# Tidy-up of the fused S4D, attention and FFN kernel: constant order, the `Step` weight-slot helpers, and the semaphore thresholds of the layer-norm jobs on four engines

A Trainium2 kernel in raw Bass, reviewed for correctness before it was run.

## The reference

~~~python
import numpy as np
import jax
import jax.numpy as jnp
def _softmax(x, axis=-1):
    return jax.nn.softmax(x, axis=axis)
def _gelu(x):
    return jax.nn.gelu(x, approximate=True)
def _silu(x):
    return jax.nn.silu(x)
def _sigmoid(x):
    return jax.nn.sigmoid(x)
def _layernorm(x, axis=-1, eps=1e-05):
    m = jnp.mean(x, axis=axis, keepdims=True)
    v = jnp.var(x, axis=axis, keepdims=True)
    return (x - m) / jnp.sqrt(v + eps)
def _scatter_add(tgt, idx, src, axis=0):
    return tgt.at[idx].add(src)
def _segment_sum(src, seg, n):
    return jax.ops.segment_sum(src, seg, n)
kernel_name = 'mk_vit_tower_d1_tok_img4096_r4_60071d'
def setup_inputs(seed: int=0):
    np.random.seed(seed)
    _w = jnp.asarray
    def _rec_inputs():
        import jax
        import jax.numpy as jnp
        _rk = jax.random.key(seed)
        x = -0.00348982 + 0.707501 * jax.random.normal(jax.random.fold_in(_rk, 1), (16, 128, 64, 2), jnp.float32)
        return x
    x = _rec_inputs()
    def _L0_tok_setup():
        import jax, jax.numpy as jnp
        import numpy as np
        H, N, S, CH, LEN = (128, 64, 128, 1, 1024)
        def _s4d_kernel(log_dt, C, B, inv_A_real, A_imag, L):
            dt = jnp.exp(log_dt)
            Cc = C[..., 0] + 1j * C[..., 1]
            Bc = B[..., 0] + 1j * B[..., 1]
            A = -jnp.exp(inv_A_real) + 1j * A_imag
            rep = H // A.shape[0]
            A = jnp.tile(A, (rep, 1))
            Bc = jnp.tile(Bc, (rep, 1))
            dtA = A * dt[:, None]
            Cc = Bc[None, :, :] * Cc
            Cc = Cc * (jnp.exp(dtA) - 1.0) / A
            ell = jnp.arange(L, dtype=jnp.float32)
            V = jnp.exp(dtA[:, :, None] * ell)
            K = 2.0 * jnp.einsum('chn,hnl->chl', Cc, V).real
            return K.astype(jnp.float32)
        key = jax.random.key(seed)
        k1, k2 = jax.random.split(key, 2)
        log_dt = jax.random.uniform(k1, (H,), minval=float(np.log(0.001)), maxval=float(np.log(0.1))).astype(jnp.float32)
        inv_A_real = jnp.full((S, N), float(np.log(0.5)), dtype=jnp.float32)
        A_imag = jnp.tile((np.pi * jnp.arange(N, dtype=jnp.float32))[None, :], (S, 1))
        B = jnp.stack([jnp.ones((S, N), jnp.float32), jnp.zeros((S, N), jnp.float32)], axis=-1)
        C = (jax.random.normal(k2, (CH, H, N, 2)) * 0.5 ** 0.5).astype(jnp.float32)
        return {'log_dt': log_dt, 'C': C, 'B': B, 'inv_A_real': inv_A_real, 'A_imag': A_imag, 'L': LEN}
    _L0_tok_all = _L0_tok_setup()
    _L0_tok_in = {k: v for k, v in _L0_tok_all.items() if k in ('log_dt', 'B', 'inv_A_real', 'A_imag')}
    del _L0_tok_all
    def _L0_attn_setup():
        import jax, jax.numpy as jnp
        import numpy as np
        import math
        B, S, D = (1, 512, 1024)
        H, KV, HD = (32, 8, 128)
        GROUPS = H // KV
        SYS_LEN, IMG_LEN = (35, 144)
        ENH, SUP = (1.5, 0.5)
        ROPE_BASE = 10000.0
        def _rope_cos_sin(seq_len, dtype):
            inv_freq = 1.0 / ROPE_BASE ** (jnp.arange(0, HD, 2, dtype=jnp.float32) / HD)
            pos = jnp.arange(seq_len, dtype=jnp.float32)
            freqs = pos[:, None] * inv_freq[None, :]
            emb = jnp.concatenate([freqs, freqs], axis=-1)
            return (jnp.cos(emb).astype(dtype), jnp.sin(emb).astype(dtype))
        def _rotate_half(x):
            x1, x2 = (x[..., :HD // 2], x[..., HD // 2:])
            return jnp.concatenate([-x2, x1], axis=-1)
        key = jax.random.key(seed)
        ks = jax.random.split(key, 5)
        scale = 0.02
        return {'hidden_states': jax.random.normal(ks[0], (B, S, D), dtype=jnp.float32), 'wq': jax.random.normal(ks[1], (H * HD, D), dtype=jnp.float32) * scale, 'wk': jax.random.normal(ks[2], (KV * HD, D), dtype=jnp.float32) * scale, 'wv': jax.random.normal(ks[3], (KV * HD, D), dtype=jnp.float32) * scale, 'wo': jax.random.normal(ks[4], (D, H * HD), dtype=jnp.float32) * scale}
    _L0_attn_all = _L0_attn_setup()
    _L0_attn_in = {k: v for k, v in _L0_attn_all.items() if k in ('wq', 'wk', 'wv', 'wo')}
    del _L0_attn_all
    def _L0_ffn_setup():
        import jax, jax.numpy as jnp
        import numpy as np
        key = jax.random.key(seed)
        k = jax.random.split(key, 6)
        x = jax.random.normal(k[0], (4, 512, 1024), jnp.float32)
        W = jax.random.normal(k[1], (1024, 1024), jnp.float32) * 0.02
        bias = jax.random.normal(k[2], (1024,), jnp.float32) * 0.02
        A = jax.random.normal(k[3], (16, 16, 1024), jnp.float32) * 0.02
        Bf = jax.random.normal(k[4], (16, 1024, 16), jnp.float32) * 0.02
        coeffs = jax.random.uniform(k[5], (16,), jnp.float32)
        scales = jnp.full((16,), 0.5, jnp.float32)
        return {'x': x, 'W': W, 'bias': bias, 'A': A, 'Bf': Bf, 'coeffs': coeffs, 'scales': scales}
    _L0_ffn_all = _L0_ffn_setup()
    _L0_ffn_in = {k: v for k, v in _L0_ffn_all.items() if k in ('W', 'bias', 'A', 'Bf', 'coeffs', 'scales')}
    del _L0_ffn_all
    return {'x': x, 'L0_tok_log_dt': _L0_tok_in['log_dt'], 'L0_tok_B': _L0_tok_in['B'], 'L0_tok_inv_A_real': _L0_tok_in['inv_A_real'], 'L0_tok_A_imag': _L0_tok_in['A_imag'], 'L0_attn_wq': _L0_attn_in['wq'], 'L0_attn_wk': _L0_attn_in['wk'], 'L0_attn_wv': _L0_attn_in['wv'], 'L0_attn_wo': _L0_attn_in['wo'], 'L0_ffn_W': _L0_ffn_in['W'], 'L0_ffn_bias': _L0_ffn_in['bias'], 'L0_ffn_A': _L0_ffn_in['A'], 'L0_ffn_Bf': _L0_ffn_in['Bf'], 'L0_ffn_coeffs': _L0_ffn_in['coeffs'], 'L0_ffn_scales': _L0_ffn_in['scales']}
def reference(x, L0_tok_log_dt, L0_tok_B, L0_tok_inv_A_real, L0_tok_A_imag, L0_attn_wq, L0_attn_wk, L0_attn_wv, L0_attn_wo, L0_ffn_W, L0_ffn_bias, L0_ffn_A, L0_ffn_Bf, L0_ffn_coeffs, L0_ffn_scales):
    import jax
    import jax.numpy as jnp
    def _L0_tok_ref(log_dt, C, B, inv_A_real, A_imag, L):
        import jax, jax.numpy as jnp
        import numpy as np
        H, N, S, CH, LEN = (128, 64, 128, 1, 1024)
        def _s4d_kernel(log_dt, C, B, inv_A_real, A_imag, L):
            dt = jnp.exp(log_dt)
            Cc = C[..., 0] + 1j * C[..., 1]
            Bc = B[..., 0] + 1j * B[..., 1]
            A = -jnp.exp(inv_A_real) + 1j * A_imag
            rep = H // A.shape[0]
            A = jnp.tile(A, (rep, 1))
            Bc = jnp.tile(Bc, (rep, 1))
            dtA = A * dt[:, None]
            Cc = Bc[None, :, :] * Cc
            Cc = Cc * (jnp.exp(dtA) - 1.0) / A
            ell = jnp.arange(L, dtype=jnp.float32)
            V = jnp.exp(dtA[:, :, None] * ell)
            K = 2.0 * jnp.einsum('chn,hnl->chl', Cc, V).real
            return K.astype(jnp.float32)
        return _s4d_kernel(log_dt, C, B, inv_A_real, A_imag, L)
    def _L0_attn_ref(hidden_states, wq, wk, wv, wo):
        import jax, jax.numpy as jnp
        import numpy as np
        import math
        B, S, D = (1, 512, 1024)
        H, KV, HD = (32, 8, 128)
        GROUPS = H // KV
        SYS_LEN, IMG_LEN = (35, 144)
        ENH, SUP = (1.5, 0.5)
        ROPE_BASE = 10000.0
        def _rope_cos_sin(seq_len, dtype):
            inv_freq = 1.0 / ROPE_BASE ** (jnp.arange(0, HD, 2, dtype=jnp.float32) / HD)
            pos = jnp.arange(seq_len, dtype=jnp.float32)
            freqs = pos[:, None] * inv_freq[None, :]
            emb = jnp.concatenate([freqs, freqs], axis=-1)
            return (jnp.cos(emb).astype(dtype), jnp.sin(emb).astype(dtype))
        def _rotate_half(x):
            x1, x2 = (x[..., :HD // 2], x[..., HD // 2:])
            return jnp.concatenate([-x2, x1], axis=-1)
        bsz, q_len, _ = hidden_states.shape
        dt = hidden_states.dtype
        q = (hidden_states @ wq.T).reshape(bsz, q_len, H, HD).transpose(0, 2, 1, 3)
        k = (hidden_states @ wk.T).reshape(bsz, q_len, KV, HD).transpose(0, 2, 1, 3)
        v = (hidden_states @ wv.T).reshape(bsz, q_len, KV, HD).transpose(0, 2, 1, 3)
        cos, sin = _rope_cos_sin(q_len, dt)
        q = q * cos + _rotate_half(q) * sin
        k = k * cos + _rotate_half(k) * sin
        k = jnp.repeat(k, GROUPS, axis=1)
        v = jnp.repeat(v, GROUPS, axis=1)
        scores = jnp.einsum('bhqd,bhkd->bhqk', q, k) / math.sqrt(HD)
        kpos = jnp.arange(q_len)
        key_scale = jnp.where(kpos < SYS_LEN, SUP, jnp.where(kpos < SYS_LEN + IMG_LEN, ENH, 1.0)).astype(dt)
        qpos = jnp.arange(q_len)
        row_sel = (qpos >= SYS_LEN + IMG_LEN)[:, None]
        scale = jnp.where(row_sel, key_scale[None, :], jnp.ones((), dt))
        scores = scores * scale
        causal = jnp.where(qpos[:, None] >= kpos[None, :], 0.0, jnp.finfo(jnp.float32).min)
        scores = scores + causal.astype(dt)
        probs = jax.nn.softmax(scores.astype(jnp.float32), axis=-1).astype(dt)
        attn = jnp.einsum('bhqk,bhkd->bhqd', probs, v)
        attn = attn.transpose(0, 2, 1, 3).reshape(bsz, q_len, H * HD)
        return attn @ wo.T
    def _L0_ffn_ref(x, W, bias, A, Bf, coeffs, scales):
        import jax, jax.numpy as jnp
        import numpy as np
        out = jnp.einsum('bsd,od->bso', x, W) + bias
        xa = jnp.einsum('bsd,erd->ebsr', x, A)
        w = coeffs * scales
        upd = jnp.einsum('ebsr,eor,e->bso', xa, Bf, w)
        return out + upd
    h = _L0_tok_ref(L0_tok_log_dt, x, L0_tok_B, L0_tok_inv_A_real, L0_tok_A_imag, 1024)
    h = h + _L0_attn_ref(_layernorm(h, axis=-1), L0_attn_wq, L0_attn_wk, L0_attn_wv, L0_attn_wo)
    h = h + _L0_ffn_ref(_layernorm(h, axis=-1), L0_ffn_W, L0_ffn_bias, L0_ffn_A, L0_ffn_Bf, L0_ffn_coeffs, L0_ffn_scales)
    return h
_drawn_inputs = setup_inputs
def setup_inputs(seed=0):
    import zlib
    import numpy as np
    out = dict(_drawn_inputs(seed))
    spreads = {'L0_tok_inv_A_real': (-0.6931471824645996, 0.2), 'L0_ffn_scales': (0.5, 0.6)}
    factors = {}
    for name, (base, spread) in spreads.items():
        noise = np.random.default_rng([zlib.crc32(name.encode()), seed]).standard_normal(out[name].shape)
        drawn = base * np.exp(spread * noise) if base else spread * noise
        out[name] = jnp.asarray(drawn.astype(out[name].dtype))
    for name, factor in factors.items():
        out[name] = (out[name] * factor).astype(out[name].dtype)
    return out
~~~

## The kernel before

This version passed the check below.

Parts that the change does not touch are left out, as marked.

~~~python
import math
from contextlib import ExitStack
import numpy as np
import concourse.bass as bass
from concourse import mybir
F32 = mybir.dt.float32
F32R = mybir.dt.float32r
I32 = mybir.dt.int32
ALU = mybir.AluOpType
ACT = mybir.ActivationFunctionType
NB, SEQ, NS = 16, 128, 64
D = 1024
A8, P = D // 128, 128
HD, NKV, GQ = 128, 8, 4
TT = 4
NT = NB * SEQ // TT
CPT = NT // SEQ
QSCALE = 1.0 / math.sqrt(HD)
EPS = 1e-5
ER = 256
NRAW, NSPLIT = 2, 4
NCHUNK, NRES = 4, 4
U_ALL = TT * NKV * CPT
H_STORES = 2 * (TT - 1)
B0, B1 = 16, 8
NTAB = B0 + B1 + A8
HBLK = 8
LORA_FIRST = 13
DVE_POS = 2
MAGIC = 12582912.0
TWO_PI_LOW = 6.283185
def s4d_and_lora_fold(nc, ins, kept, h_dram, weff_dram):
    acc, h_stored, ident = kept.acc, kept.h_stored, kept.ident
    ctx = ExitStack()
    with ctx:
        def sb(name, shape, dt=F32):
            return ctx.enter_context(nc.sbuf_tensor(name, shape, dt))
        def sem(name):
            return ctx.enter_context(nc.semaphore(name))
        hbuf = sb("hbuf", [P, TT - 1, A8, NT])
        small = sb("small", [P, 5, SEQ])
        tab = sb("tab", [P, NTAB])
        coef = sb("coef", [P, 2, SEQ, NB])
        flat = hbuf[:].rearrange("p t a n -> p (t a n)")
        def big(i):
            return flat[:, i * SEQ * NTAB:(i + 1) * SEQ * NTAB].rearrange("p (s j) -> p s j", j=NTAB)
        turn, absturn, mag = big(0), big(1), big(2)
        cosr = sb("cosr", [P, SEQ, NTAB])
        sini = sb("sini", [P, SEQ, NTAB])
        x0 = sb("x0", [P, SEQ, B0])
        y0 = sb("y0", [P, SEQ, B0])
        wa = sb("wa", [P, SEQ, A8])
        wb = sb("wb", [P, SEQ, A8])
        w2a = sb("w2a", [P, 2, HBLK, P])
        w2b = sb("w2b", [P, 2, HBLK, P])
        pa = sb("pa", [P, 2, HBLK, P])
        pb = sb("pb", [P, 2, HBLK, P])
        ex = sb("ex", [P, 2, SEQ])
        t = sb("t", [P, 8, SEQ])
        ti = sb("ti", [P, 2, SEQ], I32)
        half_pi = sb("half_pi", [P, 1])
        lora_a = sb("lora_a", [P, 2, D])
        lora_b = sb("lora_b", [P, 2, D])
        lora_w = sb("lora_w", [P, 4])
        lora_wt = kept.raw[:, 0, :].rearrange("p (n o) -> p n o", n=2)
        lora_out = kept.raw[:, 1, :].rearrange("p (n o) -> p n o", n=2)
        banks = [ctx.enter_context(nc.psum_tensor(f"s4d{i}", [P, 512], F32)) for i in range(8)]
        in_small, in_coef = sem("in_small"), sem("in_coef")
        in_lora = sem("in_lora")
        in_wt = [sem(f"in_wt{i}") for i in range(2)]
        dve_done = sem("dve_done")
# ... lines 72 to 78 left out
        NBLK = SEQ // HBLK
# ... lines 80 to 94 left out
        def _(sp):
# ... lines 96 to 118 left out
            for i in range(2):
                sp.wait_ge(lora_stored[i], 16 * 8)
            for j in range(NRAW):
                sp.dma_start(kept.raw[:, j, :], ins["wqkv"][0, FIRST_ORDER[j]]).then_inc(kept.raw_in[j], 16)
            for half in range(2):
# ... lines 124 to 129 left out
        def _(dve):
# ... lines 131 to 238 left out
            for n in range(NBLK):
# ... lines 240 to 243 left out
                product(v, n, w2b, sini[:, :, B0:B0 + B1], y0, 0, HBLK).then_inc(w2_mul, 1)
                product(v, n, pa, coef[:, 0], wa, 0, DVE_POS)
                dve.wait_ge(w2_mul, n + 1)
                v.tensor_tensor(w2a[:, d], w2a[:, d], w2b[:, d], ALU.add).then_inc(blk_ready, 1)
        @block.gpsimd
        def _(pool):
# ... lines 250 to 262 left out
            for n in range(NBLK):
                if n >= 2:
                    pool.wait_ge(blk_used, n - 1)
                product(g, n, pb, coef[:, 1], wb, 0, HBLK)
                product(g, n, pa, coef[:, 0], wa, DVE_POS, HBLK).then_inc(pool_ready, 1)
        @block.scalar
        def _(act):
            def lora_copies(some):
                for n in some:
                    act.wait_ge(lora_ready, n + 1)
                    if n >= 2:
                        act.wait_ge(lora_stored[n % 2], 16 * (n // 2))
                    nc.scalar.activation(lora_out[:, n % 2, :], banks[n % 2][:], ACT.Copy).then_inc(lora_read, 1)
            act.wait_ge(table_part, 1)
            nc.scalar.activation(mag, mag, ACT.Exp).then_inc(act_done, 1)
            lora_copies(range(0, 1))
            act.wait_ge(dve_done, marks["turn"])
            nc.scalar.activation(sini[:], turn, ACT.Sin, scale=-TWO_PI_LOW).then_inc(act_done, 1)
            lora_copies(range(1, 2))
            act.wait_ge(dve_done, marks["abs"])
            nc.scalar.activation(cosr[:], absturn, ACT.Sin, bias=half_pi[:], scale=-TWO_PI_LOW).then_inc(act_done, 1)
            nc.scalar.activation(t[:, 3, :], turn[:, :, 1], ACT.Sin, scale=TWO_PI_LOW / 2).then_inc(act_done, 1)
            lora_copies(range(2, 6))
            act.wait_ge(table_part, 2)
            nc.scalar.activation(y0[0:64], y0[0:64], ACT.Copy, scale=-1.0).then_inc(act_done, 1)
            lora_copies(range(6, LORA_FIRST))
            for n in range(SEQ // 4):
                act.wait_ge(blk_used, n // 2 + 1)
                s = slice(4 * n, 4 * n + 4)
                got = banks[2 + n % 6][:].rearrange("p (s c a) -> p s c a", s=4, a=A8)
# ... lines 293 to 300 left out
            pe.wait_ge(in_lora, 64)
            pe.wait_ge(lora_b_ready, 2)
            def lora_tile(n):
                a, oh = n // 2, n % 2
                if n >= 2:
                    pe.wait_ge(lora_read, n - 1)
                for k in range(2):
                    nc.tensor.matmul(banks[n % 2][:], lora_a[:, k, a * P:(a + 1) * P],
                                     lora_b[:, k, oh * 512:(oh + 1) * 512], start=(k == 0), stop=False)
                pe.wait_ge(in_wt[n % 2], 16 * (n // 2 + 1))
                nc.tensor.matmul(banks[n % 2][:], ident[:], lora_wt[:, n % 2, :],
                                 start=False, stop=True).then_inc(lora_ready, 1)
            for n in range(LORA_FIRST):
                lora_tile(n)
            for n in range(NBLK):
                pe.wait_ge(blk_ready, n + 1)
                pe.wait_ge(pool_ready, n + 1)
                for half in range(2):
                    m = 2 * n + half
                    if m >= 6:
                        pe.wait_ge(h_read, m - 5)
                    for j in range(4):
                        s = half * 4 + j
                        out = banks[2 + m % 6][:, j * P:(j + 1) * P]
                        nc.tensor.matmul(out, w2a[:, n % 2, s, :], pa[:, n % 2, s, :], start=True, stop=False)
                        last = nc.tensor.matmul(out, w2a[:, n % 2, s, :], pb[:, n % 2, s, :], start=False, stop=True)
                last.then_inc(blk_used, 1)
                if n in lora_after:
                    lora_tile(lora_after[n])
class Step:
    def __init__(self, tile, it, q):
        self.tile_no, self.it, self.q = tile, it, q
        self.new, self.old = 1 - q, q
    def at(self, each, rest):
        value = each * (1 + self.q) + rest
        for factor, variable in ((8 * each, self.tile_no), (2 * each, self.it)):
            value = variable * factor + value
        return value
    def tile(self, j):
        return self.at(10, j - 4)
    def split_slot(self, j):
        return (10 * (1 + self.q) - 4 + j) % NSPLIT
    def raw_slot(self, j):
        return j % NRAW
    def raw_uses(self, j):
        return self.at(10 // NRAW, (j - 4) // NRAW + 1)
    def slot_free(self, j):
        return self.chunk(j - 3 if j < 10 else 8 + 2 * (j - 10) if j < 14 else j + 1)
    def chunk(self, m):
        return self.at(14, m - 8)
    def bank(self, m):
        return (14 * (1 + self.q) - 8 + m) % NCHUNK
    def unit(self, u):
        return self.at(4, u - 4)
    def heads(self):
        return self.at(1, 0)
FIRST_ORDER = (0, 2, 3, 4, 5, 1)
class First(Step):
    def __init__(self):
        self.new = 0
    def tile(self, j):
        return j
    def split_slot(self, j):
        return j % NSPLIT
    def raw_uses(self, j):
        return j // NRAW + 1
    def slot_free(self, j):
        return j - 3
    def chunk(self, m):
        return FIRST_ORDER.index(m)
    def bank(self, m):
        return self.chunk(m) % NCHUNK
    def heads(self):
        return 0
LAST = Step(TT - 1, 3, 1)
LAST7 = Step(TT - 1, 3, 0)
def ffn_chunk(c):
    return (c, c) if c < 6 else (c + 8, c + 4)
def mean_at(job):
    return 11 + 8 * (job - 6)
def transformer(nc, ins, kept, h_dram, weff_dram, out_dram):
    acc, raw, h_stored, in_const, raw_in = kept.acc, kept.raw, kept.h_stored, kept.in_const, kept.raw_in
    cos, sin, mask, ident, mean_w, bias = kept.cos, kept.sin, kept.mask, kept.ident, kept.mean_w, kept.bias
    ctx = ExitStack()
    with ctx:
        def sb(name, shape, dt=F32):
            return ctx.enter_context(nc.sbuf_tensor(name, shape, dt))
        def sem(name):
            return ctx.enter_context(nc.semaphore(name))
# ... lines 390 to 407 left out
        chunk_ps = [ctx.enter_context(nc.psum_tensor(f"chunk{i}", [P, NT], F32)) for i in range(NCHUNK)]
        score_ps = ctx.enter_context(nc.psum_tensor("score", [P, 2, NT], F32))
        score_of = score_ps[:].rearrange("p b (h z s) -> p (b h) z s", h=2, z=2)
        mean_ps, var_ps = score_ps[:, 0, :], score_ps[:, 1, :]
        turn_ps = ctx.enter_context(nc.psum_tensor("turn", [P, NT], F32))
        attn_ps = ctx.enter_context(nc.psum_tensor("attn", [P, NT], F32))
# ... lines 414 to 431 left out
        h2_half = sem("h2_half")
        sum_step, total_ready = sem("sum_step"), sem("total_ready")
        mean_ready, mean_read = sem("mean_ready"), sem("mean_read")
        dev_ready, sq_ready, sq_read = sem("dev_ready"), sem("sq_ready"), sem("sq_read")
        var_step, var_ready, rstd_step, std_ready = sem("var_step"), sem("var_ready"), sem("rstd_step"), sem("std_ready")
        first_sum, first_odd = sem("first_sum"), sem("first_odd")
        norm_ready, x_hi, x_lo = sem("norm_ready"), sem("x_hi"), sem("x_lo")
# ... lines 439 to 443 left out
        def sums(engine, waits, n, dst):
# ... lines 445 to 448 left out
            for a in range(1, A8):
                if a > 1:
                    waits.wait_ge(sum_step, n * 6 + (a - 7))
                ins_ = engine.tensor_tensor(total[:], dst[:, 0, :] if a == 1 else total[:], dst[:, a, :], ALU.add)
                ins_.then_inc(total_ready if a == A8 - 1 else sum_step, 1)
        def square_sums(engine, waits, n, some=range(1, A8)):
            for a in some:
# ... lines 456 to 462 left out
        def _(sp):
            def load(st, j, src):
                sp.wait_ge(w_lo, st.tile(j) + 1)
                sp.dma_start(raw[:, j % NRAW, :], src).then_inc(raw_in[j % NRAW], 16)
            def step_loads(st, new, old):
                for j in range(6):
# ... lines 469 to 471 left out
            def tile_loads(tile):
                with sp.Fori(0, 3) as it:
                    for q in range(2):
                        step_loads(Step(tile, it, q), it * 2 + (1 + q), it * 2 + q)
                step_loads(Step(tile, 3, 0), 7, 6)
            for j in range(NRAW, 6):
                load(First(), j, ins["wqkv"][0, FIRST_ORDER[j]])
            with sp.Fori(0, TT - 1) as tile:
                tile_loads(tile)
                step_loads(Step(tile, 3, 1), 0, 7)
            tile_loads(TT - 1)
            def tile_of(slot):
                if 6 <= slot < 10:
                    return ins["wo"][NKV - 1, slot - 6]
                c = slot if slot < 6 else slot - 4
                return weff_dram[c % A8].rearrange("p a o -> p (a o)")
            def residual(c):
                t_, o, slot = c // A8, c % A8, c % NRES
                if c >= NRES:
                    sp.wait_ge(res_out[slot], 16 * (c // NRES))
                if c % A8 == 0:
                    sp.wait_ge(h2_half, 32 * (t_ + 1))
                sp.dma_start(res[:, slot, :], h_dram[t_][:, o, :]).then_inc(res_in[slot], 16)
            def store(c):
                slot = c % NRES
                sp.wait_ge(chunk_free, LAST.chunk(ffn_chunk(c)[0]) + (NCHUNK + 1))
                sp.dma_start(out_dram[c // A8, c % A8], res[:, slot, :]).then_inc(res_out[slot], 16)
            slots = 10 + TT * A8 - 6
            for j in range(5):
                load(LAST, j, tile_of(j))
            residual(0)
            for slot in range(slots + 1):
                if slot < 6 or 10 <= slot < slots - 1:
                    residual(slot + 1 if slot < 6 else slot - 3)
                if slot + 5 < slots:
                    load(LAST, slot + 5, tile_of(slot + 5))
                if 1 <= slot < 7 or 10 < slot:
                    store(slot - 1 if slot < 7 else slot - 5)
            for slot in range(NRES):
                sp.wait_ge(res_out[slot], 16 * (TT * A8 // NRES))
        @block.gpsimd
        def _(pool):
            g = nc.gpsimd
            def centre(n, dst):
                pool.wait_ge(mean_read, n * 1)
                for a in range(A8):
                    g.tensor_tensor(dst[:, a, :], dst[:, a, :], mean[:], ALU.subtract).then_inc(dev_ready, 1)
            def normalise(n, dst, some=range(A8)):
                pool.wait_ge(rstd_step, n * 2 + 2)
                for a in some:
                    g.tensor_tensor(dst[:, a, :], dst[:, a, :], rstd[:], ALU.mult).then_inc(norm_ready, 1)
            def job(n, dst):
                sums(g, pool, n, dst)
                centre(n, dst)
                square_sums(g, pool, n)
                normalise(n, dst)
            def load_h(n, dst, tile):
                landed = last_in if n == 7 else dev_in
                pool.dma_start(dst, h_dram[tile]).then_inc(landed, 16)
            def store_sums(tile):
                last = Step(tile, 3, 1)
                for half in range(2):
                    pool.wait_ge(chunk_free, last.chunk(6 + 4 * (half + 1)) + NCHUNK)
                    pool.dma_start(h_dram[tile][:, 4 * half:4 * half + 4, :],
                                   acc[:, 4 * half:4 * half + 4, :]).then_inc(h2_half, 16)
            pool.wait_ge(rstd_step, 2)
            for a in range(1, A8, 2):
                g.tensor_tensor(dev[:, a, :], dev[:, a, :], rstd[:], ALU.mult).then_inc(first_odd, 1)
            pool.wait_ge(h_stored, 16 * H_STORES)
            for tile in range(TT - 1):
                pool.wait_ge(x_lo, tile * 8 + 8)
                if tile == 0:
                    pool.wait_ge(chunk_ready, 6)
                load_h(tile + 1, dev[:], tile + 1)
                job(tile + 1, dev)
                store_sums(tile)
                pool.wait_ge(h2_half, tile * 32 + 32)
                pool.dma_start(acc[:], h_dram[tile + 1]).then_inc(acc_in, 16)
                pool.wait_ge(acc_in, 16 * (tile + 1))
                pool.sem_inc(acc_tiles, 1)
            pool.wait_ge(x_lo, 8 * 4)
            load_h(4, dev[:], 0)
            job(4, dev)
            pool.wait_ge(x_lo, 8 * 5)
            load_h(5, dev[:], 1)
            job_5_stored = 5
            sums(g, pool, 5, dev)
            centre(5, dev)
            square_sums(g, pool, 5)
            store_sums(TT - 1)
            normalise(5, dev, range(job_5_stored))
            pool.wait_ge(h2_half, 32 * TT)
            load_h(6, acc[:], 2)
            normalise(5, dev, range(job_5_stored, A8))
            pool.wait_ge(x_lo, 8 * 6)
            centre(6, acc)
            load_h(7, dev[:], 3)
            normalise(6, acc)
            centre(7, dev)
            normalise(7, dev)
        @block.tensor
        def _(pe):
            mm = nc.tensor.matmul
            def three(out, wah, wal, bh, bl, start, stop):
                mm(out, wah, bh, start=start, stop=False)
                mm(out, wah, bl, start=False, stop=False)
                return mm(out, wal, bh, start=False, stop=stop)
            def first_norm():
                for a in range(A8 // 2):
                    mm(mean_ps, mean_w[:], acc[:, a, :], start=(a == 0), stop=False)
                pe.wait_ge(first_sum, A8 // 2 - 1)
                mm(mean_ps, mean_w[:], total[:], start=False, stop=True).then_inc(mean_ready, 1)
                for a in range(A8):
                    pe.wait_ge(sq_ready, a + 1)
                    last = mm(var_ps, mean_w[:], sq[:, a % 2, :], start=(a == 0), stop=(a == A8 - 1))
                    last.then_inc(var_step, 1)
            def mean_of(n, units):
                pe.wait_ge(score_free, units + 1)
                pe.wait_ge(total_ready, n * 1)
                mm(mean_ps, mean_w[:], total[:], start=True, stop=True).then_inc(mean_ready, 1)
            def variance_of(n, units):
                pe.wait_ge(sq_read, n * 8)
                pe.wait_ge(score_free, units + 1)
                mm(var_ps, mean_w[:], total_sq[:], start=True, stop=True).then_inc(var_ready, 1)
            def project(st, m, j, x=None, x_count=None, midway=None):
                x = x or (xh[:], xl[:])
                pe.wait_ge(chunk_free, st.chunk(m) + 1)
                pe.wait_ge(w_lo, st.tile(j) + (NRAW + 1))
                slot = st.split_slot(j)
                for a in range(A8):
                    if midway is not None and a == A8 // 2:
                        midway()
                    if x_count is not None:
                        pe.wait_ge(x_lo, x_count + (a + 1))
                    w = slice(a * P, (a + 1) * P)
                    last = three(chunk_ps[st.bank(m)][:], wh[:, slot, w], wl[:, slot, w],
                                 x[0][:, a, :], x[1][:, a, :], a == 0, a == A8 - 1)
                last.then_inc(chunk_ready, 1)
            def turn_v(st):
                pe.wait_ge(chunk_free, st.chunk(1) + (NCHUNK + 1))
                pe.wait_ge(turn_free, st.heads() * 5 + 1)
                for u in range(CPT):
                    last = nc.tensor.transpose(turn_ps[:, u * P:(u + 1) * P], vt[:, u * P:(u + 1) * P], ident[:])
                last.then_inc(turn_ready, 1)
            def scores(st, u, mean_job=None, var_job=None):
                if u == 0:
                    pe.wait_ge(r_lo, st.heads() * 5)
                pe.wait_ge(score_free, st.unit(u) + 1)
                if mean_job is not None:
                    pe.wait_ge(mean_read, mean_job * 1)
                if var_job is not None:
                    pe.wait_ge(rstd_step, var_job * 2 + 1)
                tok = slice(u * SEQ, (u + 1) * SEQ)
                for h in range(GQ):
                    mm(score_of[:, h], qh[:, st.old, h, tok], khl[:, st.old, :, tok], start=True, stop=False)
                    last = mm(score_of[:, h, 0], ql[:, st.old, h, tok], kh[:, st.old, tok], start=False, stop=True)
                last.then_inc(score_ready, 1)
            def turn_probs(st, u):
                pe.wait_ge(prob_ready, st.unit(u) + 1)
                pe.wait_ge(turn_free, st.heads() * 5 + (u - 3))
                for h in range(GQ):
# ... lines 633 to 640 left out
            def wo_chunks(st, between=None):
                for o in range(A8):
# ... lines 643 to 646 left out
                    if o % 2 == 0:
                        pe.wait_ge(w_lo, st.tile(6 + o // 2) + (NRAW + 1))
# ... lines 649 to 676 left out
                wo_chunks(st, None if job is None else (0, lambda: variance_of(job, st.unit(0) + 4)))
            def tile_steps(tile):
                with pe.Fori(0, 3) as it:
                    for q in range(2):
                        step(Step(tile, it, q))
                step(Step(tile, 3, 0), job=tile + 1)
            pe.wait_ge(in_const, 16 * 5)
            first_norm()
            for j in range(6):
                project(First(), FIRST_ORDER[j], j, x_count=0 if j == 0 else None)
            turn_v(First())
            with pe.Fori(0, TT - 1) as tile:
                tile_steps(tile)
                step(Step(tile, 3, 1), x_job=tile + 1)
            tile_steps(TT - 1)
            step(LAST, x_job=4)
            for c in range(6, TT * A8):
                t_, o = c // A8, c % A8
                midway = None
                for n in (6, 7):
                    if c == mean_at(n):
                        midway = lambda n=n: mean_of(n, U_ALL)
                    if c == mean_at(n) + 3:
                        variance_of(n, U_ALL)
                project(LAST, *ffn_chunk(c), x=x_of(4 + t_), x_count=8 * (4 + t_) if o == 0 else None,
                        midway=midway)
        @block.scalar
        def _(act):
            def copy(dst, src, done):
                nc.scalar.activation(dst, src, ACT.Copy).then_inc(done, 1)
            def weights(st, j):
                if not (isinstance(st, First) and j < NSPLIT):
                    act.wait_ge(chunk_ready, st.slot_free(j))
                act.wait_ge(raw_in[j % NRAW], st.raw_uses(j) * 16)
                copy(wh[:, st.split_slot(j), :], raw[:, j % NRAW, :], w_hi)
            def squares(n, src, read, some=range(A8)):
                for a in some:
                    act.wait_ge(dev_ready, n * 8 + (a + 1))
                    if a >= 2:
                        act.wait_ge(read, n * 8 + (a - 1) if read is var_step else n * 8 + (a - 9))
                    nc.scalar.activation(sq[:, a % 2, :], src[:, a, :], ACT.Square).then_inc(sq_ready, 1)
            def read_mean(n):
                act.wait_ge(mean_ready, n * 1 + 1)
                copy(mean[:], mean_ps, mean_read)
            def deviation(n):
                act.wait_ge(rstd_step, n * 2 + 1)
                nc.scalar.activation(rstd[:], rstd[:], ACT.Sqrt).then_inc(std_ready, 1)
            def x_high(n, dst, src, some):
                for a in some:
                    if isinstance(n, int) and n == 0:
                        if a % 2:
                            act.wait_ge(first_odd, a // 2 + 1)
                        else:
                            act.wait_ge(norm_ready, a + 2)
                    else:
                        act.wait_ge(norm_ready, n * 8 + (a + 1))
                    copy(dst[0][:, a, :], src[:, a, :], x_hi)
            def rotate(st, j, m):
                act.wait_ge(chunk_ready, st.chunk(j) + 1)
                ps = chunk_ps[st.bank(j)]
                nc.scalar.activation(rot[0:64, :], ps[64:128, :], ACT.Copy)
                nc.scalar.activation(rot[64:128, :], ps[0:64, :], ACT.Copy).then_inc(rot_ready, 1)
            def rope_hi(st, j, m):
                act.wait_ge(rope_ready, st.heads() * 5 + (m + 1))
                dst = kh[:, st.new, :] if j == 0 else qh[:, st.new, j - 2, :]
                copy(dst, roped[:], r_hi)
            def v_split(st):
                act.wait_ge(turn_ready, st.heads() * 5 + 1)
                copy(vh[:, st.new, :], turn_ps[:], v_hi)
            def exps(st, u):
                act.wait_ge(max_ready, st.unit(u) + 1)
                for h in range(GQ):
                    x = prob[:, u % 2, h, :]
                    last = nc.scalar.activation(x, x, ACT.Exp, bias=stat[:, u % 2, 0, h:h + 1], scale=QSCALE,
                                                accum_out=stat[:, u % 2, 1, h:h + 1])
                last.then_inc(exp_ready, 1)
            def probs_hi(st, u):
                act.wait_ge(turn_ready, st.heads() * 5 + (u - 3))
                copy(pth[:], turn_ps[:], pt_hi)
            def attn_hi(st, u):
                act.wait_ge(attn_ready, st.unit(u) + 1)
                if u == 0:
                    act.wait_ge(chunk_ready, st.chunk(0))
                copy(oh[:, :, u * SEQ:(u + 1) * SEQ], attn_ps[:].rearrange("p (h s) -> p h s", h=GQ), o_hi)
            def step(st, job=None):
# ... lines 762 to 827 left out
            def tile_steps(tile):
                with act.Fori(0, 3) as it:
                    for q in range(2):
                        step(Step(tile, it, q))
                step(Step(tile, 3, 0), tile + 1)
            first, second = First(), Step(0, 0, 0)
            for j in range(NRAW):
                weights(first, j)
            squares(0, dev, var_step)
            deviation(0)
            x_high(0, (xh, xl), dev, range(A8))
            weights(first, NRAW)
            act.wait_ge(h_stored, 16 * H_STORES)
            for j in range(6):
                weights(*((first, j + 3) if j < 3 else (second, j - 3)))
                if j >= 1:
                    rotate(first, FIRST_ORDER[j - 1], j - 1)
                    rope_hi(first, FIRST_ORDER[j - 1], j - 1)
            v_split(first)
            with act.Fori(0, TT - 1) as tile:
                tile_steps(tile)
                step(Step(tile, 3, 1))
            tile_steps(TT - 1)
            step(LAST)
            for c in range(6, TT * A8):
                t_, o = c // A8, c % A8
                if c in (6, 7):
                    x_high(5, x_of(5), dev, range(4 * (c - 6), 4 * (c - 5)))
                for n, src in ((6, acc), (7, dev)):
                    stage = c - mean_at(n)
                    if stage == 0:
                        read_mean(n)
                    if stage in (1, 2):
                        squares(n, src, sq_read, range(4 * (stage - 1), 4 * stage))
                    if stage == 3:
                        deviation(n)
                    if stage == 4:
                        x_high(n, x_of(n), src, range(A8))
                if c + 7 < 10 + TT * A8 - 6:
                    weights(LAST, c + 7)
        @block.vector
        def _(dve):
            v = nc.vector
            def split_lo(dst, src, hi, done):
                v.tensor_tensor(dst, src, hi.bitcast(F32), ALU.subtract).then_inc(done, 1)
            def weights(st, j):
                slot = st.split_slot(j)
                dve.wait_ge(w_hi, st.tile(j) + 1)
                split_lo(wl[:, slot, :], raw[:, j % NRAW, :], wh[:, slot, :], w_lo)
            def deviation(n):
                if isinstance(n, int) and n == 0:
                    dve.wait_ge(var_step, A8)
                else:
                    dve.wait_ge(var_ready, n * 1)
                v.tensor_scalar(rstd[:], var_ps, EPS, None, ALU.add).then_inc(rstd_step, 1)
            def invert(n):
                dve.wait_ge(std_ready, n * 1 + 1)
                v.reciprocal(rstd[:], rstd[:]).then_inc(rstd_step, 1)
            def x_low(n, dst, src, some):
                for a in some:
                    dve.wait_ge(x_hi, n * 8 + (a + 1))
                    split_lo(dst[1][:, a, :], src[:, a, :], dst[0][:, a, :], x_lo)
            def first_norm():
                dve.wait_ge(mean_ready, 1)
                for a in range(A8):
                    v.tensor_tensor(dev[:, a, :], acc[:, a, :], mean_ps, ALU.subtract).then_inc(dev_ready, 1)
                deviation(0)
                invert(0)
                dve.wait_ge(rstd_step, 2)
                for a in range(0, A8, 2):
                    v.tensor_tensor(dev[:, a, :], dev[:, a, :], rstd[:], ALU.mult).then_inc(norm_ready, 2)
                    if a >= 2:
                        x_low(0, (xh, xl), dev, [a - 2, a - 1])
                x_low(0, (xh, xl), dev, [A8 - 2, A8 - 1])
            def rope(st, j, m):
                def seqs(x):
                    return x.rearrange("p (c s) -> p c s", c=CPT)
                def table(x):
                    return x[:].unsqueeze(1).broadcast_to([P, CPT, SEQ])
                ps = chunk_ps[st.bank(j)]
                dve.wait_ge(rot_ready, st.heads() * 5 + (m + 1))
                v.tensor_tensor(seqs(direct[:]), seqs(ps[:]), table(cos), ALU.mult).then_inc(chunk_free, 1)
                v.tensor_tensor(seqs(rot[:]), seqs(rot[:]), table(sin), ALU.mult).then_inc(rope_step, 1)
                dve.wait_ge(rope_step, st.heads() * 5 + (m + 1))
                v.tensor_tensor(roped[:], direct[:], rot[:], ALU.add).then_inc(rope_ready, 1)
            def rope_lo(st, j, m):
                dve.wait_ge(r_hi, st.heads() * 5 + (m + 1))
                hi, lo = (x[:, st.new, :] if j == 0 else y[:, st.new, j - 2, :] for x, y in ((kh, qh), (kl, ql)))
                split_lo(lo, roped[:], hi, r_lo)
            def v_copy(st):
                dve.wait_ge(chunk_ready, st.chunk(1) + 1)
                v.tensor_copy(vt[:], chunk_ps[st.bank(1)][:]).then_inc(chunk_free, 1)
            def v_split(st):
                dve.wait_ge(v_hi, st.heads() + 1)
                split_lo(vl[:, st.new, :], turn_ps[:], vh[:, st.new, :], turn_free)
            def maxima(st, u):
                dve.wait_ge(score_ready, st.unit(u) + 1)
                causal = mask[:].unsqueeze(1).broadcast_to([P, GQ, SEQ])
                v.tensor_tensor(prob[:, u % 2], score_of[:, :, 1], causal, ALU.add).then_inc(mask_step, 1)
# ... lines 927 to 1033 left out
            def tile_steps(tile):
# ... lines 1035 to 1037 left out
                step(Step(tile, 3, 0), tile + 1)
            for given, count in ((w_lo, NRAW), (chunk_free, NCHUNK), (turn_free, 1), (score_free, 1), (attn_free, 1),
                                 (acc_tiles, 1)):
                dve.sem_inc(given, count)
            dve.wait_ge(in_const, 16 * 5)
            first, second = First(), Step(0, 0, 0)
            for a in range(A8 // 2 + 1, A8):
                if a > A8 // 2 + 1:
                    dve.wait_ge(first_sum, a - A8 // 2 - 1)
                v.tensor_tensor(total[:], acc[:, a - 1, :] if a == A8 // 2 + 1 else total[:], acc[:, a, :],
                                ALU.add).then_inc(first_sum, 1)
            for j in range(NRAW):
                weights(first, j)
            first_norm()
            weights(first, NRAW)
            for j in range(6):
                weights(*((first, j + 3) if j < 3 else (second, j - 3)))
# ... lines 1055 to 1082 left out
class Kept:
    def __init__(self, nc, ctx):
        def sb(name, shape):
            return ctx.enter_context(nc.sbuf_tensor(name, shape, F32))
        def sem(name):
            return ctx.enter_context(nc.semaphore(name))
        self.acc = sb("acc", [P, A8, NT])
        self.raw = sb("raw", [P, NRAW, D])
        self.cos, self.sin = sb("cos", [P, SEQ]), sb("sin", [P, SEQ])
        self.mask, self.ident = sb("mask", [P, SEQ]), sb("ident", [P, P])
        self.mean_w = sb("mean_w", [P, P])
        self.bias = sb("bias", [P, A8])
        self.h_stored, self.in_const = sem("h_stored"), sem("in_const")
        self.raw_in = [sem(f"raw_in{i}") for i in range(NRAW)]
def program(nc, ins, out_dram, h_dram, weff_dram):
    with ExitStack() as ctx:
# ... lines 1099 to 1117 left out
def kernel(x, L0_tok_log_dt, L0_tok_B, L0_tok_inv_A_real, L0_tok_A_imag, L0_attn_wq, L0_attn_wk, L0_attn_wv,
# ... lines 1119 to 1145 left out
    ins = {k: nc.dram_tensor(f"in_{k}", v.shape, mybir.dt.from_np(v.dtype), kind="ExternalInput").ap()
           for k, v in arrays.items()}
    out = nc.dram_tensor("out_t", (TT, A8, P, NT), F32, kind="ExternalOutput").ap()
    h_dram = nc.dram_tensor("h_t", (TT, P, A8, NT), F32, kind="Internal").ap()
    weff = nc.dram_tensor("weff", (A8, P, A8, P), F32, kind="Internal").ap()
# ... lines 1151 to 1155 left out
~~~

## The change

The change simplifies the source without altering the program it emits. Layer-norm job thresholds written as `n * 1` become plain `n`, the slot helper `raw_slot` is removed because the weight paths index the raw buffer with `j % NRAW`, and `DVE_POS` moves next to `HBLK`, the block size it divides. Buffers, banks, instruction order and semaphore counts are meant to stay as they were.

~~~diff
--- before.py
+++ after.py
@@ -24,10 +24,10 @@
 H_STORES = 2 * (TT - 1)
 B0, B1 = 16, 8
 NTAB = B0 + B1 + A8
 HBLK = 8
+DVE_POS = 2
 LORA_FIRST = 13
-DVE_POS = 2
 MAGIC = 12582912.0
 TWO_PI_LOW = 6.283185
 def s4d_and_lora_fold(nc, ins, kept, h_dram, weff_dram):
     acc, h_stored, ident = kept.acc, kept.h_stored, kept.ident
@@ -339,10 +339,8 @@
     def tile(self, j):
         return self.at(10, j - 4)
     def split_slot(self, j):
         return (10 * (1 + self.q) - 4 + j) % NSPLIT
-    def raw_slot(self, j):
-        return j % NRAW
     def raw_uses(self, j):
         return self.at(10 // NRAW, (j - 4) // NRAW + 1)
     def slot_free(self, j):
         return self.chunk(j - 3 if j < 10 else 8 + 2 * (j - 10) if j < 14 else j + 1)
@@ -512,9 +510,9 @@
         @block.gpsimd
         def _(pool):
             g = nc.gpsimd
             def centre(n, dst):
-                pool.wait_ge(mean_read, n * 1)
+                pool.wait_ge(mean_read, n)
                 for a in range(A8):
                     g.tensor_tensor(dst[:, a, :], dst[:, a, :], mean[:], ALU.subtract).then_inc(dev_ready, 1)
             def normalise(n, dst, some=range(A8)):
                 pool.wait_ge(rstd_step, n * 2 + 2)
@@ -586,9 +584,9 @@
                     last = mm(var_ps, mean_w[:], sq[:, a % 2, :], start=(a == 0), stop=(a == A8 - 1))
                     last.then_inc(var_step, 1)
             def mean_of(n, units):
                 pe.wait_ge(score_free, units + 1)
-                pe.wait_ge(total_ready, n * 1)
+                pe.wait_ge(total_ready, n)
                 mm(mean_ps, mean_w[:], total[:], start=True, stop=True).then_inc(mean_ready, 1)
             def variance_of(n, units):
                 pe.wait_ge(sq_read, n * 8)
                 pe.wait_ge(score_free, units + 1)
@@ -715,9 +713,9 @@
                     if a >= 2:
                         act.wait_ge(read, n * 8 + (a - 1) if read is var_step else n * 8 + (a - 9))
                     nc.scalar.activation(sq[:, a % 2, :], src[:, a, :], ACT.Square).then_inc(sq_ready, 1)
             def read_mean(n):
-                act.wait_ge(mean_ready, n * 1 + 1)
+                act.wait_ge(mean_ready, n + 1)
                 copy(mean[:], mean_ps, mean_read)
             def deviation(n):
                 act.wait_ge(rstd_step, n * 2 + 1)
                 nc.scalar.activation(rstd[:], rstd[:], ACT.Sqrt).then_inc(std_ready, 1)
@@ -877,12 +875,12 @@
             def deviation(n):
                 if isinstance(n, int) and n == 0:
                     dve.wait_ge(var_step, A8)
                 else:
-                    dve.wait_ge(var_ready, n * 1)
+                    dve.wait_ge(var_ready, n)
                 v.tensor_scalar(rstd[:], var_ps, EPS, None, ALU.add).then_inc(rstd_step, 1)
             def invert(n):
-                dve.wait_ge(std_ready, n * 1 + 1)
+                dve.wait_ge(std_ready, n + 1)
                 v.reciprocal(rstd[:], rstd[:]).then_inc(rstd_step, 1)
             def x_low(n, dst, src, some):
                 for a in some:
                     dve.wait_ge(x_hi, n * 8 + (a + 1))
~~~

## The check

The check is the build for the chip, then a run in the instruction-level simulator with its race detector on. The run must end, and the outputs must be finite and agree with the reference within bounds. The ways it can end:

A. it passes
B. a data race: two accesses to the same memory (SBUF, PSUM or DRAM) that nothing orders, a PSUM bank conflict among them
C. a semaphore race: a wait that different increments can meet, or an increment or clear that is not ordered with a wait and can change what the wait sees
D. deadlock or hang: instructions wait on each other for ever, whether the build finds the cycle, the simulator stops, or the run times out
E. NaN or inf turns up in an output or on the way
F. wrong values: finite, but they differ from the reference by more than the check allows
G. a read of memory that was never written or still holds another tile's data, or an access out of bounds
H. the build refuses the kernel: no space, an operand or instruction that the hardware rules do not allow, or a check of the builder such as low-precision accumulation
I. the chip stops the program with an error

## The review, before the run

**Layer-norm thresholds.** This is the riskiest area, because these waits order the only copies of `total`, `mean`, `rstd` and the `score_ps` banks that serve as `mean_ps` and `var_ps`. Counting increments per job:

- `total_ready`: `sums` increments it once per job, at `a == A8 - 1`. Job 0 uses `first_sum` instead, so job n brings it to n. `pe.wait_ge(total_ready, n)` is exact.
- `mean_ready`: `first_norm` on the tensor engine gives 1 for job 0, and `mean_of` adds one per job. Job n makes it n+1, which `act.wait_ge(mean_ready, n + 1)` matches.
- `mean_read`: job 0 has no copy, since the vector engine subtracts `mean_ps` directly. `read_mean(n)` therefore brings it to n, and `pool.wait_ge(mean_read, n)` matches.
- `var_ready`: job 0 goes through `var_step`, and each later `variance_of` adds one. `dve.wait_ge(var_ready, n)` matches; the `n == 0` branch is untouched.
- `std_ready`: the scalar engine's `deviation` increments it once for every job including 0. Job n makes it n+1, which `dve.wait_ge(std_ready, n + 1)` matches.

Each new threshold equals the old one for every n. None is looser, so no new data race or semaphore race can come from them. None is tighter, so no new hang can either.

**Loop variables in the waits.** On gpsimd the tiles come from `for tile in range(TT - 1)`, so n is a Python integer there. On the tensor and scalar engines n can be `tile + 1` with `tile` from `Fori`; the vector engine's `tile_steps` passes `tile + 1` in the same way.

Without the multiply, `wait_ge` receives `tile + 1` directly. Runtime expressions already reach it as `st.heads() + 1` (`v_hi`) and `st.unit(u) + 1` (`score_ready`). `n * 8 + (a + 1)` already builds on the same value of n. At trips 0, 1, 2 the thresholds are 1, 2, 3 for n and 2, 3, 4 for n+1, as before. The last tile passes the Python integer 4, and the tail uses 6 and 7. Each engine's expression comes from that engine's own loop, so no register crosses engines.

This deserves the least trust: a builder that accepted a product but refused a bare sum would fail the build. The existing sums passed to `wait_ge` make that unlikely.

**Removed `raw_slot`.** Every visible access to the raw buffer writes the index out. The load is `raw[:, j % NRAW, :]` with `raw_in[j % NRAW]`; the scalar and vector `weights` functions use `j % NRAW` too. `First` inherits from `Step` but does not override `raw_slot`, and no visible line calls it. A call in the omitted lines would raise an attribute error at build. The omitted step code schedules helpers such as `weights(st, j)` and `load`, which are shown in full and do not need it.

**Moved `DVE_POS`.** It is still 2 and still a module constant defined before any function runs. The vector engine takes `product(..., 0, DVE_POS)` and gpsimd takes `DVE_POS, HBLK`, so the eight positions of `pa` remain covered once, 0–1 and 2–7. `LORA_FIRST` is still 13 and does not depend on it.

**Checked and unchanged.**
- `sum_step` still waits on `n * 6 + (a - 7)`; for n = 1, a = 2 that is 1.
- `rstd_step` still gains two per job: normalise waits on `2n + 2` and the square root on `2n + 1`.
- `split_slot`, `raw_uses`, `slot_free`, `chunk` and `bank` are untouched, so weight and PSUM reuse is as in the passing version.
- No tile, dtype, operand, DMA or matmul start/stop flag changes. SBUF and PSUM use, written state and numerics are the same.

A 95%, B 0.5%, C 0.5%, D 1%, E 0.3%, F 0.5%, G 0.2%, H 2%, I 0%.

Forecast: A

## The result

The version passed the check.

## Which parts matter

Each of these was run through the same check:

- the change without its part at lines 516 to 516 (from `pool.wait_ge(mean_read, n * 1)`) of the kernel before: passed the check
- the change without its part at lines 590 to 590 (from `pe.wait_ge(total_ready, n * 1)`) of the kernel before: passed the check
- the change without its part at lines 881 to 884 (from `dve.wait_ge(var_ready, n * 1)`) of the kernel before: passed the check

## Why

The version passed because every edit left the emitted thresholds and values equal to those of the kernel before.

**`mean_ready`.** `first_norm` on the tensor engine raises it to 1 for job 0, and `mean_of` adds one per later job. Before the matmul of job n it is n, and after it n+1. `act.wait_ge(mean_ready, n + 1)` is therefore the exact threshold.

Had the tidy-up kept only `n`, job 1 would find the semaphore already at 1. The scalar engine could then run `copy(mean[:], mean_ps, mean_read)` before the matmul. `mean_ps` is `score_ps[:, 0, :]`, so this would be a PSUM race against the tensor engine (not run).

**`std_ready`.** It has the same shape, because the scalar engine's `deviation` increments it for job 0 as well. `dve.wait_ge(std_ready, n + 1)` holds `v.reciprocal(rstd[:], rstd[:])` behind the `Sqrt` on the same buffer. With `n`, the reciprocal could start first (not run).

**`total_ready`, `mean_read`, `var_ready`.** Job 0 touches none of them. It uses `first_sum`, reads `mean_ps` directly, and waits on `var_step`. Job n therefore brings each to n, and the plain `n` waits are exact.

An extra `+ 1` on `total_ready` would hang the layer norm (not run). In gpsimd's `job`, `sums` comes first and `centre` after it. The tensor engine would wait in `mean_of` for a sum that gpsimd makes only in its next job. Gpsimd would stand in `centre` waiting for `mean_read`, which `read_mean` raises only after that matmul.

**The wait argument's form.** Inside the `Fori` loops n is `tile + 1`. After the edit `wait_ge` can receive that sum with no product in it. The changed version built and ended, so the builder accepts it.

Three runs put back one part each: `pool.wait_ge(mean_read, n * 1)`, `pe.wait_ge(total_ready, n * 1)`, and lines 881 to 884, which hold both `dve.wait_ge(var_ready, n * 1)` and `dve.wait_ge(std_ready, n * 1 + 1)`. All passed, so at these places either spelling passes. On gpsimd the printed loop is a Python `range`, so there the two spellings are the same integer.

**`raw_slot`.** The printed accesses in `transformer` write `j % NRAW` out, in the load, in the scalar copy and in the vector split. A call left on any path the build runs would have raised an attribute error. The build finished, so no such call was reached.

**`DVE_POS`.** It is still 2 and still set at module level before any function runs. The vector engine takes `0, DVE_POS` of `pa` and gpsimd takes `DVE_POS, HBLK`. The eight positions stay covered once each, whatever the order of the constants.

**What the evidence does not settle.** No run puts back `read_mean`, `raw_slot` or the constant's place; they rest on the whole version's pass and on reading the code. The wait in `invert` was put back only together with the one on `var_ready`. Whether `n * 1` and `n` lower to the same instructions is not shown. For jobs 6 and 7 the callers of `sums` are not printed, so their `total_ready` increments rest on the passing runs.

## On a chip

No run on a chip is shown. The Trainium skill's page "PSUM — Partial Sum Buffer" says that two engines meeting in one bank and quadrant are not arbitrated and raise an error; `mean_ps` and `var_ps` share `score_ps` with the attention scores, so a chip run rests on the same waits that the simulator accepted. The code shows these thresholds unchanged, so the edit itself adds no new exposure there.

## The review in hindsight

The forecast was right. The deciding step was comparing old and new thresholds for every n, which ruled out both a looser and a tighter wait. Counting each semaphore's increments with job 0 treated apart showed why the thresholds are what they are. `mean_ready` and `std_ready` include job 0 and need `n + 1`; the other three skip it and need `n`.

The review placed least trust in the bare loop sum passed to `wait_ge`, a fair choice, but its precedents were weaker than it said. Inside the loops `st.heads() + 1` and `st.unit(u) + 1` go through `Step.at`, which multiplies `tile_no` and `it` by a factor. The expression `n * 8 + (a + 1)` multiplies too. None of them is a sum with no product, so they did not close that point; the build did.

The line "`sums` increments it once per job" was stated for all jobs. The printed gpsimd code calls `sums` for jobs 1 to 5 only, and the caller for 6 and 7 is in left-out lines. The comparison of old and new thresholds did not need that count.

## What to carry to other kernels

When a tidy-up rewrites semaphore thresholds, first show that each is equal to the old one for every trip, then count the increments with the first job apart, since a special first job decides between `n` and `n + 1`. Where a threshold holds a loop variable, look for an earlier use of exactly the same form; a similar expression is weaker evidence. For a removed helper, search every path that the build runs, the omitted ones included.
